# A change to a kernel

A Trainium2 kernel in raw Bass. Each change is traced through the code before it is run; then its result is given, and at the end why.

## The inputs

From the reference program:

~~~python
kernel_name = 'mk_macaron_d1_jaxref_r4_4d23a0'
_drawn_inputs = setup_inputs
def setup_inputs(seed: int=0):
    np.random.seed(seed)
    _w = jnp.asarray
    def _L0_attn_setup():
        import jax, jax.numpy as jnp
        import numpy as np
        EPS = 1e-08
        key = jax.random.key(seed)
        k0, k1, k2, k3 = jax.random.split(key, 4)
        B, S, D = (8, 512, 256)
        scale = 1.0 / np.sqrt(D)
        x = jax.random.normal(k0, (B, S, D), dtype=jnp.float32)
        Wq = jax.random.normal(k1, (D, D), dtype=jnp.float32) * scale
        Wk = jax.random.normal(k2, (D, D), dtype=jnp.float32) * scale
        Wv = jax.random.normal(k3, (D, D), dtype=jnp.float32) * scale
        return {'x': x, 'Wq': Wq, 'Wk': Wk, 'Wv': Wv}
    _L0_attn_in = _L0_attn_setup()
    def _L0_ffn_setup():
        import jax, jax.numpy as jnp
        import numpy as np
        D_MODEL = 256
        H_SHARED = 512
        H_ROUTED = 256
        N_EXPERTS = 8
        TOP_K = 2
        key = jax.random.key(seed)
        ks = jax.random.split(key, 8)
        B, T = (2, 512)
        sc_d = 1.0 / np.sqrt(D_MODEL)
        sc_hs = 1.0 / np.sqrt(H_SHARED)
        sc_hr = 1.0 / np.sqrt(H_ROUTED)
        return {'x': jax.random.normal(ks[0], (B, T, D_MODEL), dtype=jnp.float32), 'router_w': jax.random.normal(ks[1], (N_EXPERTS, D_MODEL), dtype=jnp.float32) * sc_d, 'router_bias': jnp.zeros((N_EXPERTS,), dtype=jnp.float32), 'sw1': jax.random.normal(ks[2], (D_MODEL, H_SHARED), dtype=jnp.float32) * sc_d, 'sw3': jax.random.normal(ks[3], (D_MODEL, H_SHARED), dtype=jnp.float32) * sc_d, 'sw2': jax.random.normal(ks[4], (H_SHARED, D_MODEL), dtype=jnp.float32) * sc_hs, 'ew1': jax.random.normal(ks[5], (N_EXPERTS, D_MODEL, H_ROUTED), dtype=jnp.float32) * sc_d, 'ew2': jax.random.normal(ks[6], (N_EXPERTS, H_ROUTED, D_MODEL), dtype=jnp.float32) * sc_hr}
    _L0_ffn_in = _L0_ffn_setup()
    _d = {'L0_attn_x': _L0_attn_in['x'], 'L0_attn_Wq': _L0_attn_in['Wq'], 'L0_attn_Wk': _L0_attn_in['Wk'], 'L0_attn_Wv': _L0_attn_in['Wv'], 'L0_ffn_router_w': _L0_ffn_in['router_w'], 'L0_ffn_router_bias': _L0_ffn_in['router_bias'], 'L0_ffn_sw1': _L0_ffn_in['sw1'], 'L0_ffn_sw3': _L0_ffn_in['sw3'], 'L0_ffn_sw2': _L0_ffn_in['sw2'], 'L0_ffn_ew1': _L0_ffn_in['ew1'], 'L0_ffn_ew2': _L0_ffn_in['ew2']}
    _x0 = _d['L0_attn_x']
    _d['L0_attn_x'] = jax.random.normal(jax.random.fold_in(jax.random.key(seed), 1), (8, 1024, 256), dtype=_x0.dtype)
    del _x0
    return _d
def setup_inputs(seed=0):
    import zlib
    import numpy as np
    out = dict(_drawn_inputs(seed))
    spreads = {'L0_ffn_router_bias': (0.0, 0.1)}
    factors = {}
    for name, (base, spread) in spreads.items():
        noise = np.random.default_rng([zlib.crc32(name.encode()), seed]).standard_normal(out[name].shape)
        drawn = base * np.exp(spread * noise) if base else spread * noise
        out[name] = jnp.asarray(drawn.astype(out[name].dtype))
    for name, factor in factors.items():
        out[name] = (out[name] * factor).astype(out[name].dtype)
    return out
~~~

## The kernel

This version passes the check below. Parts that the changes do not touch are left out, as marked.

~~~python
from contextlib import ExitStack
import numpy as np
import concourse.bass as bass
from concourse import mybir
F32 = mybir.dt.float32
F32R = mybir.dt.float32r
BF16 = mybir.dt.bfloat16
I32 = mybir.dt.int32
ALU = mybir.AluOpType
ACT = mybir.ActivationFunctionType
AX = mybir.AxisListType
P = 128
B, S, D = 8, 1024, 256
TOKENS = B * S
TILES = TOKENS // P
J = 4
CH = TILES // J
N = J * P
KD = D // P
FS = 512
M = FS // P
E, TOPK = 8, 2
HR = 256
BR = 2 * P
CAP = TOKENS + BR
ROW = D + 8
PAIRS = (TOPK * TOKENS + E * (BR - 1)) // BR
SPARE = E * BR
TURNS = [(PAIRS - i + 3) // 4 for i in range(4)]
LN_EPS, FFT_EPS, GATE_EPS = 1e-5, 1e-8, 1e-9
NF = D // 2
HM = NF - 1
TINY = 1e-30
DVE_A, DVE_T, POOL_T, ACT_T = 84, 36, 20, 8
C_ID, C_TRI, C_ONE, C_RESE, C_RESJ = 0, 128, 256, 384, 416
C_BASE, C_ONE8, C_COL, C_END = 448, 456, 464, 465
def constants():
# ... lines 38 to 63 left out
    sign = ((1.0 - 2.0 * (np.arange(D) % 2)) / D).astype(np.float32).reshape(1, D)
    return {"c_main": c, "c_sign": sign, "c_fwd": fwd, "c_inv": inv, "c_tok": tok.reshape(P, 2 * TILES), "c_fill": fill}
class Tally:
    def __init__(self, eng, sem):
        self.eng, self.sem, self.n, self.reg = eng, sem, 0, 0
    def link(self, ins):
        self.n += 1
        ins.then_inc(self.sem, 1)
    def settle(self):
        self.eng.wait_ge(self.sem, self.reg + self.n)
def run_steps(eng, step, lo, a, b, hi, unroll, tally=None, per_turn=0):
    for s in range(lo, a):
        step(s, s % unroll, s // unroll)
    n0 = tally.n if tally else 0
    with eng.Fori(0, (b - a) // unroll) as i:
        if tally:
            tally.reg = i * per_turn
        for u in range(unroll):
            step(i * unroll + (a + u), (a + u) % unroll, i + a // unroll)
    if tally:
        assert tally.n - n0 == per_turn, (tally.n - n0, per_turn)
        tally.reg = 0
        tally.n = n0 + per_turn * ((b - a) // unroll)
    for s in range(b, hi):
        step(s, s % unroll, s // unroll)
def inside(c, n):
    return not isinstance(c, int) or 0 <= c < n
def atleast(eng, sem, value):
    if not isinstance(value, int) or value > 0:
        eng.wait_ge(sem, value)
def build(nc, x, wq, wk, wv, rw, rb, sw1, sw3, sw2, ew1, ew2, c_main, c_fwd, c_inv, c_tok, c_fill, c_sign, out):
    ctx = ExitStack()
    with ctx:
        def sb(name, shape, dt):
            return ctx.enter_context(nc.sbuf_tensor(name, shape, dt))
        def sem(name):
            return ctx.enter_context(nc.semaphore(name))
        lists = nc.dram_tensor("lists", (E * CAP + SPARE, ROW), F32, kind="Internal").ap()
        results = nc.dram_tensor("results", (2 * TOKENS + 2 * SPARE, D), F32, kind="Internal").ap()
        X = sb("X", [P, TILES, D], F32)
        EW = {(w, h): sb(f"ew{w}_{h}", [P, E * KD * HR], F32R) for w in (1, 2) for h in "hl"}
        gates = sb("gates", [P, 2, TILES], F32)
        cst = sb("cst", [P, C_END], F32)
        tok = sb("tok", [P, 2 * TILES], I32)
        tri_b = sb("tri_b", [P, P], BF16)
        ones_b = sb("ones_b", [P, P], BF16)
        carry = sb("carry", [P, E], F32)
        table = sb("table", [1, 2 * PAIRS + E], I32)
        st = sb("st", [P, 2, J, 6], F32)
        mv = sb("mv", [P, 2, J, 2], F32)
# ... lines 114 to 118 left out
        RW = {h: sb(f"rw{h}", [P, KD, E], F32R) for h in "hl"}
# ... lines 120 to 130 left out
        cursor = {}
        def place(phase, name, shape, dt, at=None):
            size = int(np.prod(shape[1:])) * (2 if dt == BF16 else 4)
            if at is None:
                at = cursor.get(phase, 0)
                cursor[phase] = (at + size + 31) // 32 * 32
            where[name] = at
            assert at + size <= region_size, (phase, name, at + size, region_size)
            return nc.alloc_sbuf_tensor_at(f"{phase}_{name}", shape, dt, offset=region_at + at)
        where = {}
        SW = {(w, h): place("a", f"sw{w}{h}", [P, 2 * FS], F32R) for w in (1, 3, 2) for h in "hl"}
        rows = place("a", "rows", [P, 2, J, ROW], F32)
        small = place("a", "small", [P, 14, J, E], F32)
        XT = {h: place("a", f"xt{h}", [P, 2, KD, N], F32R) for h in "hl"}
        gate_u = place("a", "gate_u", [P, 2, N], F32)
        sig_t = place("a", "sig_t", [E, N], F32)
        U = {h: place("a", f"u{h}", [P, M, N], F32R) for h in "hl"}
        tail_at = where["ul"] + 4 * M * N + 4 * 2 * J * (NF + 1) // 2
        prob = place("a", "prob", [P, J, E], F32, (tail_at + 31) // 32 * 32)
        inc_b = place("a", "inc_b", [P, 2, E, J], BF16, where["prob"] + 4 * J * E)
        slots = place("a", "slots", [P, 2, 2, J], I32, where["inc_b"] + 4 * J * E)
        calc, blocks = small[:, 0:2].rearrange("p a j e -> p (a j) e"), small[:, 2].rearrange("p j e -> p (j e)")
        raw_sw = [{1: place("w", "raw_sw1", [P, 2 * FS], F32, where["rows"]),
                   3: place("w", "raw_sw3", [P, 2 * FS], F32, where["rows"] + 4 * 2 * FS),
                   2: place("w", "raw_sw2", [P, 2 * FS], F32, where["gate_u"])}]
        raw_sw.append({1: raw_sw[0][1], 3: raw_sw[0][3],
                       2: place("w", "raw_sw2_again", [P, 2 * FS], F32, where["rows"] + 2 * 4 * 2 * FS)})
        raw_rw = place("w", "raw_rw", [E, D], F32, where["small"])
        raw_rb = place("w", "raw_rb", [1, J, E], F32, where["small"] + 4 * D)
        raw_ew = {1: place("w", "raw_ew1", [P, E, KD, HR], F32, where["xth"]),
                  2: place("w", "raw_ew2", [P, E, KD, HR], F32, where["uh"])}
        XB = place("b", "xb", [P, 4, 2, ROW], F32, where["rows"])
        XBT = {h: place("b", f"xbt{h}", [P, 4, KD, 2, P], F32R, where["sw1h"] + n * 4 * 4 * KD * BR) for n, h in enumerate("hl")}
        YB = place("b", "yb", [P, 4, 2, D], F32, where["sw1h"] + 2 * 4 * 4 * KD * BR)
        W1 = {h: place("b", f"w1{h}", [P, 3, KD * HR], F32R, where["xth"] + n * 4 * 3 * KD * HR) for n, h in enumerate("hl")}
        HB = place("b", "hb", [P, 2, 2 * HR], F32, where["xth"] + 2 * 4 * 3 * KD * HR)
        HT = {h: place("b", f"ht{h}", [P, 4, KD, BR], F32R, where[f"u{h}"]) for h in "hl"}
        goal = place("b", "goal", [P, 12, 2], I32, where["gate_u"])
        WF = {h: place("t", f"wf{h}", [P, KD, 3, D], F32R) for h in "hl"}
        XA = {h: place("t", f"xa{h}", [P, KD, N], F32R) for h in "hl"}
        FK = place("t", "fk", [P, J, D], F32)
        YG = place("t", "yg", [P, 2, J, D], F32)
        XN = place("t", "xn", [P, J, D], F32)
        SQ = place("t", "sq", [P, 2 * J, D], F32)
        KV = place("t", "kv", [P, J, D], F32)
        PX = place("t", "px", [P, J, D], F32)
        FQ = place("t", "fq", [P, 2, J, D], F32)
        TA = place("t", "ta", [P, J, HM], F32)
        TB = place("t", "tb", [P, J, HM], F32)
        VT = place("t", "vt", [P, 2, N], F32)
        WI = place("t", "wi", [P, 2, D], F32)
        RB = place("t", "rb", [P, 2 * J, NF + 1], F32)
        raw_w = [place("t", f"raw_w{i}", [P, KD, D], F32, where["sq"] + i * 4 * KD * D) for i in range(3)]
        raw_fwd = place("t", "raw_fwd", [P, KD, D], F32, where["sq"] + 3 * 4 * KD * D)
        YF = place("f", "yf", [P, 4, 2, J, D], F32)
        bank = ctx.enter_context(nc.psum_tensor("bank", [P, 8, 512], F32))
        def apart(eng):
            eng.sem_inc(s_passed, 1)
        s_passed = sem("passed")
        s_const, s_small, s_raw, s_raw_e = sem("const_in"), sem("small_ok"), sem("raw_in"), [sem("raw_e1"), sem("raw_e2")]
        s_whi, s_wlo, s_ehi, s_elo, s_rps = sem("w_hi"), sem("w_lo"), sem("e_hi"), sem("e_lo"), sem("router_w_ps")
        s_spare, s_mat, s_mps, s_mhi, s_mlo = sem("spare_rows"), sem("mat_in"), sem("mat_ps"), sem("mat_hi"), sem("mat_lo")
        s_x = [sem("x_in0"), sem("x_in1")]
        s_var, s_rstd = sem("var_ok"), sem("rstd_ok")
        s_xn, s_tps, s_xh, s_xl = sem("xn_ok"), sem("xt_ps"), sem("xt_h"), sem("xt_l")
        s_rt, s_rsig = sem("router_ps"), sem("router_sig")
        s_logit, s_prob, s_mask, s_rank, s_slot = (sem("logits"), sem("prob_ok"), sem("mask_ok"), sem("rank_ps"),
                                                   sem("slots_ok"))
        s_hps, s_sig, s_u, s_uh, s_ul = sem("h_ps"), sem("sig_ok"), sem("u_ok"), sem("u_hi"), sem("u_lo")
        s_ops, s_xout, s_scat, s_gated = sem("o_ps"), sem("x_out"), sem("scattered"), sem("gates_ok")
        s_ends, s_tcol, s_trow, s_table, s_tail = (sem("ends_ok"), sem("table_col"), sem("table_ps"), sem("table_ok"),
                                                   sem("tail_rows"))
        s_xb = [sem(f"xb_in{i}") for i in range(4)]
        s_bps, s_bh, s_bl, s_mm1, s_gelu = sem("xb_ps"), sem("xb_h"), sem("xb_l"), sem("h1_ps"), sem("gelu_ok")
        s_goal, s_w1h, s_w1l, s_hh, s_hl, s_yps, s_yok = sem("goal_ok"), sem("w1_h"), sem("w1_l"), sem("ht_h"), sem("ht_l"), sem("y_ps"), sem("y_ok")
        s_ysc = [sem(f"y_out{i}") for i in range(4)]
        s_yg, s_comb, s_txn, s_full, s_atp, s_ah, s_al = (sem("yg_in"), sem("combined"), sem("a_xn"), sem("shift_added"),
                                                         sem("a_xt_ps"), sem("a_xt_h"), sem("a_xt_l"))
        s_kps, s_vps, s_qps, s_cps, s_ptp = sem("k_ps"), sem("v_ps"), sem("q_ps"), sem("c_ps"), sem("p_t_ps")
        s_ksq, s_kev, s_ksum, s_root = sem("k_squares"), sem("k_out"), sem("k_sum"), sem("inverse")
# ... lines 211 to 220 left out
        YW = [32 * n for n in TURNS]
        block = ctx.enter_context(nc.Block())
        @block.sync
        def _(sp):
            sp.dma_start(cst[:], c_main).then_inc(s_const, 16)
            sp.dma_start(tok[:], c_tok).then_inc(s_const, 16)
            def shared_weights(layer):
                for w, src in ((1, sw1), (3, sw3), (2, sw2)):
                    k = KD if w != 2 else M
                    sp.dma_start(raw_sw[layer][w][:].rearrange("p (k n) -> p k n", k=k),
                                 src.rearrange("(k p) n -> p k n", p=P)).then_inc(s_raw, 16)
# ... lines 232 to 238 left out
            fill = c_fill.bitcast(F32)
            sp.dma_start(lists[E * CAP:E * CAP + SPARE, :], fill[SPARE:2 * SPARE, :]).then_inc(s_spare, 16)
            def load_x(c, par, half):
                atleast(sp, s_x[par], half * 16)
                sp.dma_start(X[:, bass.ds(c * J, J), :], x_d[:, bass.ds(c * J, J), :]).then_inc(s_x[par], 16)
            run_steps(sp, load_x, 0, 2, CH, CH, 2)
            def phase_b(layer):
                sp.wait_ge(s_ends, layer + 1)
                for e in range(E):
                    end = sp.value_load(table[0:1, 2 * PAIRS + e:2 * PAIRS + e + 1], min_val=e * CAP,
                                        max_val=e * CAP + TOKENS)
                    sp.dma_start(lists[bass.ds(end, BR), :], fill[e * BR:(e + 1) * BR, :]).then_inc(s_tail, 16)
                sp.wait_ge(s_spare, 16)
                sp.wait_ge(s_table, layer + 1)
                sp.wait_ge(s_tail, E * 16 * (layer + 1))
                sp.wait_ge(s_scat, 2 * J * 16 * CH * (layer + 1))
                p0 = PAIRS * layer
                def step(n, slot, q):
                    atleast(sp, s_goal, n + (p0 - 3) if not isinstance(n, int) or n >= 4 else 0)
                    row = sp.value_load(table[0:1, bass.ds(n, 1)], min_val=0, max_val=E * CAP + SPARE - BR)
                    sp.dma_start(XB[:, slot, :, :],
                                 lists[bass.ds(row, BR), :].rearrange("(b p) r -> p b r", p=P)).then_inc(s_xb[slot], 16)
                run_steps(sp, step, 0, 4, PAIRS - 3, PAIRS, 4)
            def results_in(layer):
                for i in range(4):
                    sp.wait_ge(s_ysc[i], YW[i] * (layer + 1))
            phase_b(0)
            results_in(0)
            for i, src in enumerate((wk, wv, wq)):
                sp.dma_start(raw_w[i][:], src.rearrange("(k p) n -> p k n", p=P)).then_inc(s_mat, 16)
            sp.dma_start(raw_fwd[:], c_fwd.rearrange("(k p) n -> p k n", p=P)).then_inc(s_mat, 16)
            sp.dma_start(WI[:], c_inv.rearrange("(k p) n -> p k n", p=P)).then_inc(s_mat, 16)
            def load_results(c, par, half):
                atleast(sp, s_comb, c)
                for k in range(2):
                    sp.dma_start(YG[:, k, :, :], res_d[:, k, bass.ds(c * J, J), :]).then_inc(s_yg, 16)
            run_steps(sp, load_results, 0, 2, CH, CH, 2)
            sp.wait_ge(s_comb, CH)
            sp.wait_ge(s_atp, CH)
            shared_weights(1)
            phase_b(1)
            results_in(1)
            def load_last(c, slot, q):
                atleast(sp, s_fc, c - 3)
                for k in range(2):
                    sp.dma_start(YF[:, slot, k, :, :], res_d[:, k, bass.ds(c * J, J), :]).then_inc(s_f[slot], 16)
            sp.wait_ge(s_yok, 2 * PAIRS)
            run_steps(sp, load_last, 0, 4, CH, CH, 4)
            sp.wait_ge(s_store, 16 * CH)
        @block.gpsimd
        def _(pool):
            ch = Tally(pool, s_pool)
            def rstd_of(q, count, chunk=None):
                pool.wait_ge(s_var, count)
                apart(pool)
# ... lines 294 to 308 left out
            def steps_a(layer):
                g0, v0 = CH * layer, 2 * CH * layer
                def step(s, par, half):
                    if inside(s + 3, CH):
                        rstd_of(1 - par, s + (v0 + 4))
                    if inside(s + 1, CH):
                        c, g, q = s + 1, s + (g0 + 1), 1 - par
                        pool.wait_ge(s_slot, g + 1)
                        for k in range(TOPK):
                            atleast(pool, s_scat, g * 128 + 64 * k)
                            ch.link(pool.tensor_copy(rows[:, q, :, D:D + 1].bitcast(I32),
                                                     tok[:, bass.ds(c * J + k * TILES, J)].unsqueeze(2)))
                            ch.settle()
                            apart(pool)
                            for j in range(J):
                                pool.indirect_dma_start(
                                    out=lists, out_offset=bass.IndirectOffsetOnAxis(ap=slots[:, q, k, j:j + 1], axis=0),
                                    in_=rows[:, q, j, :], in_offset=None).then_inc(s_scat, 16)
                return step
            def phase_b(layer):
                def step(n, u, q):
                    pool.wait_ge(s_yok, n + (PAIRS * layer + 1))
                    apart(pool)
                    for blk in range(2):
                        pool.indirect_dma_start(
                            out=results,
                            out_offset=bass.IndirectOffsetOnAxis(ap=goal[:, u, blk:blk + 1], axis=0),
                            in_=YB[:, u % 4, blk, :], in_offset=None).then_inc(s_ysc[u % 4], 16)
                run_steps(pool, step, 0, 12, PAIRS - 11, PAIRS, 12)
# ... lines 338 to 342 left out
                def power_sum(lo):
                    part = SQ[:, lo:lo + J]
                    return pool.tensor_tensor(part[:, :, 1:NF], part[:, :, 1:NF], part[:, :, NF + 1:], ALU.add)
# ... lines 346 to 386 left out
        def _(act):
            def copy(o, i):
                return act.activation(o, i, ACT.Copy)
            def shared_weights(layer):
                act.wait_ge(s_raw, 128 + 48 * layer)
                for w in (1, 3, 2):
                    copy(SW[w, "h"][:], raw_sw[layer][w][:]).then_inc(s_whi, 1)
            def router_weights():
                act.wait_ge(s_rps, 1)
                copy(RW["h"][:], bank[:, 7, 0:KD * E].rearrange("p (k e) -> p k e", k=KD)).then_inc(s_whi, 1)
            def steps_a(layer):
                g0, v0 = CH * layer, 2 * CH * layer
                def sigmoid_gate(s, m):
                    n = s * M + (g0 * M + m)
                    act.wait_ge(s_hps, n + 1)
                    atleast(act, s_ul, n - 1)
                    act.activation(gate_u[:, m % 2, :], bank[:, 2 + 2 * (m % 2), :], ACT.Sigmoid).then_inc(s_sig, 1)
                def high_u(s, m):
                    n = s * M + (g0 * M + m)
                    act.wait_ge(s_u, n + 1)
                    if m == 0:
                        atleast(act, s_ops, s * 2 + 2 * g0)
                    copy(U["h"][:, m, :], gate_u[:, m % 2, :]).then_inc(s_uh, 1)
                def step(s, par, half):
                    now, nxt, far = inside(s, CH), inside(s + 1, CH), inside(s + 2, CH)
                    if now:
                        high_u(s, 0)
                        high_u(s, 1)
                        sigmoid_gate(s, 2)
                        high_u(s, 2)
                    if nxt:
                        act.wait_ge(s_rt, s + (g0 + 2))
                        atleast(act, s_logit, s + (g0 + 1))
                        act.activation(sig_t[:], bank[0:E, 6, :], ACT.Sigmoid).then_inc(s_rsig, 1)
                    if now:
                        sigmoid_gate(s, 3)
                    if nxt:
                        act.wait_ge(s_logit, s + (g0 + 2))
                        atleast(act, s_gated, s + (g0 + 1))
                        copy(prob[:].rearrange("p j e -> p (j e)"), bank[:, 7, 0:J * E]).then_inc(s_prob, 1)
                    if far:
                        act.wait_ge(s_rstd, s + (v0 + 3))
                        atleast(act, s_scat, s * 128 + 128 * (g0 + 1) if now else 128 * g0)
                        for j in range(J):
                            ins = act.activation(rows[:, par, j, 0:D],
                                                 X[:, bass.ds((s + 2) * J + j, 1), :].rearrange("p a d -> p (a d)"),
                                                 ACT.Identity, bias=shift[:, par, j:j + 1], scale=rstd[:, par, j:j + 1])
                        ins.then_inc(s_xn, 1)
                    if now:
                        high_u(s, 3)
                    if nxt:
                        sigmoid_gate(s + 1, 0)
                        sigmoid_gate(s + 1, 1)
                    if far:
                        act.wait_ge(s_tps, s + (g0 + 3))
                        copy(XT["h"][:, par, :, :], bank[:, 0:2, :]).then_inc(s_xh, 1)
                act.wait_ge(s_wlo, 4 + 3 * layer)
                act.wait_ge(s_elo, 8)
                return step
            def expert_weights():
                for w in (1, 2):
                    act.wait_ge(s_raw_e[w - 1], 16)
                    raw = raw_ew[w][:].rearrange("p e k n -> p (e k n)")
                    for i in range(0, E * KD * HR, 1024):
                        copy(EW[w, "h"][:, i:i + 1024], raw[:, i:i + 1024]).then_inc(s_ehi, 1)
            def phase_b(layer):
                p0 = PAIRS * layer
                def rows_high(s, u):
                    act.wait_ge(s_bps, s + (p0 + 3))
                    atleast(act, s_mm1, s + (p0 - 1))
                    copy(XBT["h"][:, (u + 2) % 4].rearrange("p k b t -> p (k b t)"),
                         bank[:, 1 - u % 2, :]).then_inc(s_bh, 1)
                def weight_high(s, u):
                    e = act.value_load(table[0:1, bass.ds(s + (PAIRS + 2), 1)], min_val=0, max_val=E - 1)
                    atleast(act, s_mm1, s + p0)
                    copy(W1["h"][:, (u + 2) % 3], EW[1, "h"][:].rearrange("p (e n) -> p e n", e=E)[:, bass.ds(e, 1), :]
                         .rearrange("p a n -> p (a n)")).then_inc(s_w1h, 1)
                def step(s, u, q):
                    par = u % 2
                    if isinstance(s, int) and s < 0:
                        weight_high(s, u)
                        rows_high(s, u)
                    elif inside(s + 2, PAIRS):
                        rows_high(s, u)
                        weight_high(s, u)
                    if inside(s, PAIRS):
                        act.wait_ge(s_mm1, s + (p0 + 1))
                        atleast(act, s_hl, s + (p0 - 1))
                        act.activation(HB[:, par], bank[:, 2 + par, :], ACT.Gelu).then_inc(s_gelu, 1)
                        act.wait_ge(s_gelu, s + (p0 + 1))
                        atleast(act, s_yps, s + (p0 - 3))
                        copy(HT["h"][:, u % 4].rearrange("p m t -> p (m t)"), HB[:, par]).then_inc(s_hh, 1)
                act.wait_ge(s_table, layer + 1)
                act.wait_ge(s_hps, M * CH * (layer + 1))
                run_steps(act, step, -2, 12, PAIRS - 11, PAIRS, 12)
# ... lines 482 to 518 left out
                    ca.settle()
                    ca.link(act.activation(inverse, inverse, ACT.Ln, bias=fft_eps[:, 0:1]))
                    ca.settle()
                    act.activation(inverse, inverse, ACT.Exp, scale=-1.0).then_inc(s_root, 1)
                if far:
                    act.wait_ge(s_rstd, s + (CH + 3))
                    atleast(act, s_atp, s + 2)
                    for j in range(J):
                        ins = act.activation(XN[:, j, :],
                                             X[:, bass.ds((s + 2) * J + j, 1), :].rearrange("p a d -> p (a d)"),
                                             ACT.Identity, bias=shift[:, par, j:j + 1],
                                             scale=rstd[:, par, j:j + 1])
                    ins.then_inc(s_txn, 1)
            shared_weights(0)
            router_weights()
            expert_weights()
            run_steps(act, steps_a(0), -2, 2, CH - 2, CH, 2)
            phase_b(0)
            act.wait_ge(s_mat, 80)
            for i in range(3):
                for k in range(KD):
                    act.wait_ge(s_mps, 2 * i + k + 1)
                    copy(WF["h"][:, k, i, :], bank[:, 2 * i + k, 0:D]).then_inc(s_mhi, 1)
            ca = Tally(act, s_act)
            run_steps(act, attention, -2, 4, CH - 2, CH, 2, ca, ACT_T)
            act.wait_ge(s_qps, CH)
            shared_weights(1)
            attention(CH, 0, CH // 2)
            step_a = steps_a(1)
            step_a(-2, 0, -1)
            step_a(-1, 1, -1)
            attention(CH + 1, 1, CH // 2)
            act.wait_ge(s_aps, 2 * CH)
            run_steps(act, step_a, 0, 2, CH - 2, CH, 2)
            phase_b(1)
            def add_shift(c, par, half):
                for j in range(J):
                    t = c * J + j
                    xt = X[:, bass.ds(t, 1), :].rearrange("p a d -> p (a d)")
                    ins = act.activation(xt, xt, ACT.Identity, bias=shift_a[:, bass.ds(t, 1)])
                ins.then_inc(s_full, 1)
            act.wait_ge(s_xout, 4 * CH)
            run_steps(act, add_shift, 0, 2, CH, CH, 2)
            def store(c, par, half):
                act.wait_ge(s_fc, c + 1)
                act.dma_start(out_d[:, bass.ds(c * J, J), :], X[:, bass.ds(c * J, J), :]).then_inc(s_store, 16)
            run_steps(act, store, 0, 2, CH, CH, 2)
        @block.tensor
        def _(pe):
            def three(o, a, b, first, last):
                pe.matmul(o, a("h"), b("h"), start=first, stop=False)
                pe.matmul(o, a("h"), b("l"), start=False, stop=False)
                return pe.matmul(o, a("l"), b("h"), start=False, stop=last)
            def router_weights():
                pe.wait_ge(s_raw, 128)
                pe.wait_ge(s_const, 32)
                for k in range(KD):
                    ins = pe.transpose(bank[:, 7, k * E:(k + 1) * E], raw_rw[:, k * P:(k + 1) * P], ident[0:E, 0:E])
                ins.then_inc(s_rps, 1)
                pe.matmul(bank[:, 6, 0:J * E], ones_f[0:1, :], raw_rb[:].rearrange("p j e -> p (j e)"),
                          start=True, stop=True).then_inc(s_rps, 1)
            def steps_a(layer):
                g0 = CH * layer
                def transposes(c, par):
                    g = c + g0
                    if layer and isinstance(c, int) and c == 2:
                        pe.wait_ge(s_aout, 2 * CH)
                    pe.wait_ge(s_xn, g + 1)
                    atleast(pe, s_xl, g)
                    atleast(pe, s_xout, (g - 2) * 2)
                    for k in range(KD):
                        for j in range(J):
                            ins = pe.transpose(bank[:, k, j * P:(j + 1) * P], rows[:, par, j, k * P:(k + 1) * P], ident)
                    ins.then_inc(s_tps, 1)
                def router(c, par):
                    g = c + g0
                    pe.wait_ge(s_xl, g + 1)
                    atleast(pe, s_xout, g * 2 - 3)
                    for k in range(KD):
                        ins = three(bank[0:E, 6, :], lambda h: RW[h][:, k, :], lambda h: XT[h][:, par, k, :],
                                    k == 0, k == KD - 1)
                    ins.then_inc(s_rt, 1)
                def probabilities(c, par):
                    g = c + g0
                    pe.wait_ge(s_rsig, g + 1)
                    atleast(pe, s_slot, g)
                    apart(pe)
                    for j in range(J):
                        ins = pe.transpose(bank[:, 7, j * E:(j + 1) * E], sig_t[:, j * P:(j + 1) * P], ident[0:E, 0:E])
                    ins.then_inc(s_logit, 1)
                def ranks(c, par):
                    g = c + g0
                    pe.wait_ge(s_mask, g + 1)
                    pe.matmul(bank[:, 7, 64:64 + J * E], tri_b[:], inc_b[:, 0].rearrange("p e j -> p (e j)"),
                              start=True, stop=False)
                    pe.matmul(bank[:, 7, 64:64 + J * E], ones_b[:], inc_b[:, 1].rearrange("p e j -> p (e j)"),
                              start=False, stop=True)
                    pe.matmul(bank[:, 7, 128:128 + E], ones_b[:], inc_b[:, 1, :, J - 1], start=True,
                              stop=True).then_inc(s_rank, 1)
                def hidden(c, par, m):
                    n = c * M + (g0 * M + m)
                    atleast(pe, s_u, n - 1)
                    for w, o in ((1, 2 + 2 * (m % 2)), (3, 3 + 2 * (m % 2))):
                        for k in range(KD):
                            ins = three(bank[:, o, :], lambda h: SW[w, h][:, k * FS + m * P:k * FS + (m + 1) * P],
                                        lambda h: XT[h][:, par, k, :], k == 0, k == KD - 1)
                    ins.then_inc(s_hps, 1)
# ... lines 626 to 641 left out
                def table_rows():
                    pe.wait_ge(s_tcol, layer + 1)
                    for i in range(2):
                        ins = pe.transpose(bank[0:1, 7, 256 + i * PAIRS:256 + (i + 1) * PAIRS], blocks[0:PAIRS, i:i + 1],
                                           ident[0:PAIRS, 0:PAIRS])
                    ins.then_inc(s_trow, 1)
                def step(s, par, half):
                    now, nxt, far = inside(s, CH), inside(s + 1, CH), inside(s + 2, CH)
                    if now:
                        hidden(s, par, 2)
                    if isinstance(s, int) and s == CH - 1:
                        table_rows()
                    if nxt:
# ... lines 655 to 669 left out
            def phase_b(layer):
                p0 = PAIRS * layer
                def load_expert(s, par):
                    pe.reg_load(offset[par], table[0:1, bass.ds(s + PAIRS, 1)])
                def weights_at(par):
                    return pe.snap(offset[par], min_val=0, max_val=E - 1)
                def expert(w, h, e, lo, n):
                    v = EW[w, h][:].rearrange("p (e n) -> p e n", e=E)
                    return v[:, bass.ds(e, 1), lo:lo + n].rearrange("p a n -> p (a n)")
                def step(s, u, q):
                    par = u % 2
                    if inside(s + 2, PAIRS):
                        slot = (u + 2) % 4
                        pe.wait_ge(s_xb[slot], (q * 3 + (u + 2) // 4) * 16 + (YW[slot] // 2 * layer + 16))
                        atleast(pe, s_bl, s + (p0 + 1))
                        if isinstance(s, int) and s == -1:
                            pe.wait_ge(s_xout, 2 * CH * (layer + 1))
                        for k in range(KD):
                            for blk in range(2):
                                ins = pe.transpose(bank[:, 1 - par, (2 * k + blk) * P:(2 * k + blk + 1) * P],
                                                   XB[:, slot, blk, k * P:(k + 1) * P], ident)
                        ins.then_inc(s_bps, 1)
                    if inside(s - 2, PAIRS):
                        before = weights_at(par)
                    if inside(s, PAIRS):
                        pe.wait_ge(s_bl, s + (p0 + 1))
                        pe.wait_ge(s_w1h, s + (p0 + 1))
                        pe.wait_ge(s_w1l, s + (p0 + 1))
                        atleast(pe, s_gelu, s + (p0 - 1))
                        for m in range(KD):
                            for k in range(KD):
                                ins = three(bank[:, 2 + par, m * BR:(m + 1) * BR],
                                            lambda h: W1[h][:, u % 3, k * HR + m * P:k * HR + (m + 1) * P],
                                            lambda h: XBT[h][:, u % 4, k].rearrange("p b t -> p (b t)"),
                                            k == 0, k == KD - 1)
                        ins.then_inc(s_mm1, 1)
                    if inside(s - 1, PAIRS):
                        load_expert(s - 1, 1 - par)
                    if inside(s - 2, PAIRS):
                        pe.wait_ge(s_hl, s + (p0 - 1))
                        atleast(pe, s_yok, s + (p0 - 3))
                        for blk in range(2):
                            for m in range(KD):
                                ins = three(bank[:, 6 + par, blk * D:(blk + 1) * D],
                                            lambda h: HT[h][:, (u + 2) % 4, m, blk * P:(blk + 1) * P],
                                            lambda h: expert(2, h, before, m * HR, HR), m == 0, m == KD - 1)
                        ins.then_inc(s_yps, 1)
                pe.wait_ge(s_table, layer + 1)
                offset = [pe.alloc_register(f"expert_{layer}_{par}") for par in range(2)]
                run_steps(pe, step, -2, 12, PAIRS - 11, PAIRS + 2, 12)
            def attention_weights():
                pe.wait_ge(s_mat, 80)
                for i in range(3):
                    for m in range(KD):
                        for k in range(KD):
                            ins = pe.matmul(bank[:, 2 * i + m, 0:D], raw_w[i][:, k, m * P:(m + 1) * P],
                                            raw_fwd[:, k, :], start=(k == 0), stop=(k == KD - 1))
                        ins.then_inc(s_mps, 1)
            def attention(s, par, half):
                prev, now, nxt, old = inside(s - 1, CH), inside(s, CH), inside(s + 1, CH), inside(s - 2, CH)
                def spectrum(i, to):
                    for j in range(J):
                        for k in range(KD):
                            ins = three(bank[:, to + j // 2, (j % 2) * D:(j % 2 + 1) * D],
                                        lambda h: XA[h][:, k, j * P:(j + 1) * P], lambda h: WF[h][:, k, i, :],
                                        k == 0, k == KD - 1)
                    return ins
                if now:
                    if isinstance(s, int) and s == 0:
                        pe.wait_ge(s_mlo, 2)
                    pe.wait_ge(s_al, s + 1)
                    atleast(pe, s_qev, s)
                    spectrum(0, 2).then_inc(s_kps, 1)
                if old:
                    pe.wait_ge(s_p, s - 1)
                    atleast(pe, s_aout, s * 2 - 4)
                    for r in range(2):
                        for j in range(J):
                            ins = pe.transpose(bank[:, r, j * P:(j + 1) * P], FQ[:, par, j, r * NF:(r + 1) * NF], ident)
                    ins.then_inc(s_ptp, 1)
                if now:
                    atleast(pe, s_vused, s)
                    spectrum(1, 4).then_inc(s_vps, 1)
                if now:
                    pe.wait_ge(s_kev, s + 1)
                    spectrum(2, 2).then_inc(s_qps, 1)
                if nxt:
                    pe.wait_ge(s_txn, s + 2)
                    atleast(pe, s_ph, s - 1)
# ... lines 759 to 774 left out
                if old:
# ... lines 776 to 778 left out
                    for half_ in range(2):
                        for i in range(2):
                            j = 2 * half_ + i
                            for r in range(2):
                                ins = pe.matmul(bank[:, half_, i * D:(i + 1) * D], VT[:, r, j * P:(j + 1) * P],
                                                WI[:, r, :], start=(r == 0), stop=(r == 1))
                        ins.then_inc(s_aps, 1)
            router_weights()
# ... lines 787 to 802 left out
        def _(dve):
            ch = Tally(dve, s_dve)
            def low(o, v, h):
                return dve.tensor_tensor(o, v, h.bitcast(F32), ALU.subtract)
            def bc(a, n):
                return a.to_broadcast(n)
            def stats(c, par):
                for j in range(J):
                    ch.link(dve.bn_stats(st[:, par, j, :], X[:, bass.ds(c * J + j, 1), :].rearrange("p a d -> p (a d)")))
                ch.settle()
                apart(dve)
                for j in range(J):
                    ins = dve.bn_aggr(mv[:, par, j, :], st[:, par, j, :])
                ins.then_inc(s_var, 1)
            def shared_weights(layer):
                if layer:
                    dve.wait_ge(s_kvd, CH)
                for i, w in enumerate((1, 3, 2)):
                    dve.wait_ge(s_whi, 4 * layer + i + 1)
                    low(SW[w, "l"][:], raw_sw[layer][w][:], SW[w, "h"][:]).then_inc(s_wlo, 1)
            def router_weights():
                dve.wait_ge(s_whi, 4)
                low(RW["l"][:], bank[:, 7, 0:KD * E].rearrange("p (k e) -> p k e", k=KD), RW["h"][:]).then_inc(s_wlo, 1)
                dve.wait_ge(s_rps, 2)
                ch.link(dve.tensor_copy(bias_r[:].rearrange("p j e -> p (j e)"), bank[:, 6, 0:J * E]))
            def steps_a(layer):
                g0 = CH * layer
                flat = "p j e -> p (j e)"
                (sel, gt, eq, rk, msk, cnt, pick2, slotv, prod2) = (small[:, 0], small[:, 1], small[:, 2], small[:, 3],
                                                                    small[:, 4], small[:, 5], small[:, 6:8],
                                                                    small[:, 8], small[:, 9:11])
                m8, few = small[:, 11], small[:, 12].rearrange(flat)
                gsum = small[:, 13].rearrange(flat)
                res_e, res_j = cst[:, C_RESE:C_RESE + J * E], cst[:, C_RESJ:C_RESJ + J * E]
                def route(c):
# ... lines 838 to 912 left out
                def hidden(s, m):
                    n = s * M + (g0 * M + m)
                    gu = gate_u[:, m % 2, :]
                    dve.wait_ge(s_sig, n + 1)
                    ch.link(dve.tensor_tensor(gu, gu, bank[:, 2 + 2 * (m % 2), :], ALU.mult))
                    ch.settle()
                    dve.tensor_tensor(gu, gu, bank[:, 3 + 2 * (m % 2), :], ALU.mult).then_inc(s_u, 1)
                def low_u(s, m):
                    n = s * M + (g0 * M + m)
                    dve.wait_ge(s_uh, n + 1)
                    low(U["l"][:, m, :], gate_u[:, m % 2, :], U["h"][:, m, :]).then_inc(s_ul, 1)
                def expert_ends():
                    ch.settle()
                    dve.tensor_copy(table[:, 2 * PAIRS:2 * PAIRS + E], carry[0:1, :]).then_inc(s_ends, 1)
                def block_table():
                    n8, m, nb, cb, past = calc[:, 0], calc[:, 1].bitcast(I32), calc[:, 2], calc[:, 3], calc[:, 4:6]
                    sums, left, col = calc[:, 6, 0:2], calc[:, 7, 0:1], cst[:, C_COL:C_COL + 1]
                    ch.settle()
# ... lines 931 to 952 left out
                def table_out():
                    dve.wait_ge(s_trow, layer + 1)
                    dve.tensor_copy(table[:, 0:2 * PAIRS], bank[0:1, 7, 256:256 + 2 * PAIRS]).then_inc(s_table, 1)
                def step(s, par, half):
# ... lines 957 to 968 left out
                    if now:
                        low_u(s, 0)
                        low_u(s, 1)
                        if isinstance(s, int) and s == CH - 1:
                            block_table()
                        hidden(s, 2)
                        low_u(s, 2)
                        hidden(s, 3)
                        if isinstance(s, int) and s == CH - 1:
                            table_out()
                    if nxt:
# ... lines 980 to 982 left out
                    if nxt:
                        hidden(s + 1, 0)
                        places(s + 1, 1 - par)
                        if isinstance(s, int) and s + 2 == CH:
                            expert_ends()
                        hidden(s + 1, 1)
# ... lines 989 to 1000 left out
            def phase_b(layer):
                p0 = PAIRS * layer
                dve.wait_ge(s_table, layer + 1)
                dve.wait_ge(s_hps, M * CH * (layer + 1))
                def rows_low(s, u):
                    flat = "p k b t -> p (k b t)"
                    dve.wait_ge(s_bh, s + (p0 + 3))
                    low(XBT["l"][:, (u + 2) % 4].rearrange(flat), bank[:, 1 - u % 2, :],
                        XBT["h"][:, (u + 2) % 4].rearrange(flat)).then_inc(s_bl, 1)
                def weight_low(s, u):
                    e = dve.value_load(table[0:1, bass.ds(s + (PAIRS + 2), 1)], min_val=0, max_val=E - 1)
                    atleast(dve, s_mm1, s + p0)
                    dve.tensor_copy(W1["l"][:, (u + 2) % 3], EW[1, "l"][:].rearrange("p (e n) -> p e n", e=E)
                                    [:, bass.ds(e, 1), :].rearrange("p a n -> p (a n)")).then_inc(s_w1l, 1)
                def step(s, u, q):
                    par, slot = u % 2, (u + 2) % 4
                    if isinstance(s, int) and s < 0:
                        weight_low(s, u)
                        rows_low(s, u)
                    elif inside(s + 2, PAIRS):
                        rows_low(s, u)
                        weight_low(s, u)
                    if inside(s, PAIRS):
                        dve.wait_ge(s_hh, s + (p0 + 1))
                        low(HT["l"][:, u % 4].rearrange("p m t -> p (m t)"), HB[:, par],
                            HT["h"][:, u % 4].rearrange("p m t -> p (m t)")).then_inc(s_hl, 1)
                    if inside(s - 2, PAIRS):
                        dve.wait_ge(s_yps, s + (p0 - 1))
                        atleast(dve, s_ysc[slot], (q * 3 + ((u + 2) // 4 - 1)) * 32 + YW[slot] * layer)
                        dve.tensor_copy(YB[:, slot].rearrange("p b d -> p (b d)"), bank[:, 6 + par, :]).then_inc(s_yok, 1)
                    if inside(s + 2, PAIRS):
                        dve.tensor_copy(goal[:, (u + 2) % 12, :], XB[:, slot, :, D].bitcast(I32)).then_inc(s_goal, 1)
                run_steps(dve, step, -2, 12, PAIRS - 11, PAIRS + 2, 12)
            def attention(s, par, half, meanwhile=None):
# ... lines 1035 to 1115 left out
            for i in range(3):
                for k in range(KD):
                    dve.wait_ge(s_mhi, 2 * i + k + 1)
                    ch.link(low(WF["l"][:, k, i, :], bank[:, 2 * i + k, 0:D], WF["h"][:, k, i, :]))
            ch.settle()
            dve.nop().then_inc(s_mlo, 2)
            run_steps(dve, attention, -2, 4, CH - 2, CH, 2, ch, DVE_T)
            def next_layer():
                shared_weights(1)
                step = steps_a(1)
                step(-3, 1, -2)
                return step
# ... lines 1128 to 1151 left out
_INS = ["L0_attn_x", "L0_attn_Wq", "L0_attn_Wk", "L0_attn_Wv", "L0_ffn_router_w", "L0_ffn_router_bias", "L0_ffn_sw1",
        "L0_ffn_sw3", "L0_ffn_sw2", "L0_ffn_ew1", "L0_ffn_ew2"]
def kernel(**inputs):
    import concourse.bacc as bacc
    from concourse.bass_utils import run_bass_kernel_spmd
    nc = bacc.Bacc("TRN2", target_bir_lowering=False, num_devices=1)
    data = {f"in_{n}": np.ascontiguousarray(inputs[n]) for n in _INS}
    data.update({f"in_{n}": a for n, a in constants().items()})
    args = {n: nc.dram_tensor(n, a.shape, mybir.dt.from_np(a.dtype), kind="ExternalInput").ap() for n, a in data.items()}
    out = nc.dram_tensor("out_0", (B, S, D), F32, kind="ExternalOutput").ap()
    build(nc, *(args[f"in_{n}"] for n in _INS), args["in_c_main"], args["in_c_fwd"], args["in_c_inv"], args["in_c_tok"],
          args["in_c_fill"], args["in_c_sign"], out)
    return run_bass_kernel_spmd(nc, [data], core_ids=[0]).results[0]["out_0"]
~~~

## The check

Each version is built for the chip and then run in the instruction-level simulator with its race detector on. The run must end, and the outputs must be finite and agree with the reference within bounds. A version can fail by a data race, a semaphore race, a deadlock, NaN or inf, wrong values, a read of memory that it has not written, or a refusal by the build. The simulator fills memory that was never written with NaN and refuses most reads of bytes that still belong to an earlier tile.

## Change 1, to the kernel above

~~~diff
--- before.py
+++ after.py
@@ -163,9 +163,12 @@
         XBT = {h: place("b", f"xbt{h}", [P, 4, KD, 2, P], F32R, where["sw1h"] + n * 4 * 4 * KD * BR) for n, h in enumerate("hl")}
         YB = place("b", "yb", [P, 4, 2, D], F32, where["sw1h"] + 2 * 4 * 4 * KD * BR)
         W1 = {h: place("b", f"w1{h}", [P, 3, KD * HR], F32R, where["xth"] + n * 4 * 3 * KD * HR) for n, h in enumerate("hl")}
-        HB = place("b", "hb", [P, 2, 2 * HR], F32, where["xth"] + 2 * 4 * 3 * KD * HR)
+        HB = place("b", "hb", [P, 2, 2 * HR], F32, where["gate_u"])
         HT = {h: place("b", f"ht{h}", [P, 4, KD, BR], F32R, where[f"u{h}"]) for h in "hl"}
-        goal = place("b", "goal", [P, 12, 2], I32, where["gate_u"])
+        goal = place("b", "goal", [P, 12, 2], I32, where["small"])
+        at = [where["xth"] + (6 + i) * 4 * KD * HR for i in range(2)] + [where["sig_t"], where["ul"] + 4 * M * N]
+        raw_w = [place("b", f"raw_w{i}", [P, KD, D], F32, at[i]) for i in range(3)]
+        raw_fwd = place("b", "raw_fwd", [P, KD, D], F32, at[3])
         WF = {h: place("t", f"wf{h}", [P, KD, 3, D], F32R) for h in "hl"}
         XA = {h: place("t", f"xa{h}", [P, KD, N], F32R) for h in "hl"}
         FK = place("t", "fk", [P, J, D], F32)
@@ -180,8 +183,6 @@
         VT = place("t", "vt", [P, 2, N], F32)
         WI = place("t", "wi", [P, 2, D], F32)
         RB = place("t", "rb", [P, 2 * J, NF + 1], F32)
-        raw_w = [place("t", f"raw_w{i}", [P, KD, D], F32, where["sq"] + i * 4 * KD * D) for i in range(3)]
-        raw_fwd = place("t", "raw_fwd", [P, KD, D], F32, where["sq"] + 3 * 4 * KD * D)
         YF = place("f", "yf", [P, 4, 2, J, D], F32)
         bank = ctx.enter_context(nc.psum_tensor("bank", [P, 8, 512], F32))
         def apart(eng):
@@ -263,15 +264,16 @@
                 for i in range(4):
                     sp.wait_ge(s_ysc[i], YW[i] * (layer + 1))
             phase_b(0)
-            results_in(0)
             for i, src in enumerate((wk, wv, wq)):
                 sp.dma_start(raw_w[i][:], src.rearrange("(k p) n -> p k n", p=P)).then_inc(s_mat, 16)
             sp.dma_start(raw_fwd[:], c_fwd.rearrange("(k p) n -> p k n", p=P)).then_inc(s_mat, 16)
-            sp.dma_start(WI[:], c_inv.rearrange("(k p) n -> p k n", p=P)).then_inc(s_mat, 16)
+            results_in(0)
             def load_results(c, par, half):
                 atleast(sp, s_comb, c)
                 for k in range(2):
                     sp.dma_start(YG[:, k, :, :], res_d[:, k, bass.ds(c * J, J), :]).then_inc(s_yg, 16)
+                if isinstance(c, int) and c == 0:
+                    sp.dma_start(WI[:], c_inv.rearrange("(k p) n -> p k n", p=P)).then_inc(s_mat, 16)
             run_steps(sp, load_results, 0, 2, CH, CH, 2)
             sp.wait_ge(s_comb, CH)
             sp.wait_ge(s_atp, CH)
@@ -534,7 +536,6 @@
             expert_weights()
             run_steps(act, steps_a(0), -2, 2, CH - 2, CH, 2)
             phase_b(0)
-            act.wait_ge(s_mat, 80)
             for i in range(3):
                 for k in range(KD):
                     act.wait_ge(s_mps, 2 * i + k + 1)
@@ -718,7 +719,7 @@
                 offset = [pe.alloc_register(f"expert_{layer}_{par}") for par in range(2)]
                 run_steps(pe, step, -2, 12, PAIRS - 11, PAIRS + 2, 12)
             def attention_weights():
-                pe.wait_ge(s_mat, 80)
+                pe.wait_ge(s_mat, 64)
                 for i in range(3):
                     for m in range(KD):
                         for k in range(KD):
@@ -737,6 +738,7 @@
                 if now:
                     if isinstance(s, int) and s == 0:
                         pe.wait_ge(s_mlo, 2)
+                        pe.wait_ge(s_mat, 80)
                     pe.wait_ge(s_al, s + 1)
                     atleast(pe, s_qev, s)
                     spectrum(0, 2).then_inc(s_kps, 1)
~~~

### Trace

1. The diff, hunk by hunk.
 - Layout, phase b: `HB` moves to `where["gate_u"]`, `goal` to `where["small"]`. `raw_w` and `raw_fwd` move from phase t (on `SQ`) to phase b, at `xth`+12288, `xth`+14336, `sig_t` and `ul`+8192.
 - The old phase t placements go.
 - SP: the four raw loads come before `results_in(0)`. The `WI` load moves into `load_results` at c == 0. All five still increment `s_mat`.
 - ACT: `act.wait_ge(s_mat, 80)` goes.
 - PE: `attention_weights` waits for 64 instead of 80.
 - PE: `attention` at s == 0 gains `pe.wait_ge(s_mat, 80)`.

2. Byte map, relative to the region. `SW` fills 0..24576, `rows` 24576..33024, `small` ..34816, `xth` ..43008, `xtl` ..51200, `gate_u` ..55296, `sig_t` ..57344, `uh` ..65536, `ul` ..73728, and `prob` starts at 75808.
 In phase b, `W1` h and l take 34816..47104 and `HT` takes 57344..73728.
 New placements: `raw_w0` 47104..49152, `raw_w1` 49152..51200, `HB` 51200..55296, `raw_w2` 55296..57344, `raw_fwd` 73728..75776, `goal` 33024..33120. No two phase b tensors overlap, and `raw_fwd` stops 32 bytes below `prob`. The region already holds `slots`, which ends at 76128, so there is room.

3. Can `HB` overwrite `gate_u` while DVE still reads it in `low_u(15, 3)`? ACT's first Gelu follows `act.wait_ge(s_mm1, s + (p0 + 1))`. PE increments `s_mm1` after `pe.wait_ge(s_bl, ...)`, and `s_bl` comes from `rows_low` in DVE's `phase_b`, after the whole of phase a on that engine. The Trainium skill's page on TensorE states that the VectorE queue is strict FIFO. The readers in `high_u` are on ACT itself, and their results feed `low_u` through `s_uh`. The `s_bl` wait closes this for both layers.

4. Does `goal` hit live data in `small`? Its 96 bytes cover `n8`, `m` and `nb` of `calc`, while `blocks` begins at 33280. DVE writes `goal` only after `dve.wait_ge(s_table, layer + 1)`. `table_out` waits for `s_trow`, and PE increments that after `s_tcol`, so the table was already computed. Part of `block_table` is left out, but `table_out` follows it on the same engine.
 Afterwards `XN` (32768..36864) covers `goal`. ACT's first `XN` write waits for `s_rstd` at 17 on statistics of the next layer. Those lines are partly left out. The printed `load_results` comes after `results_in(0)`, hence after every scatter that reads `goal`, and combining needs that `YG` data. In the last layer `YF` ends at 32768, below `goal`. No fault appears on the printed lines.

5. May the early raw DMAs overwrite `XT` or `sig_t`? PAIRS is 18424 // 256 = 71. SP's last phase b trip, n = 70, waits for `s_goal` at 67. A `goal` copy follows `rows_low` on DVE, whose `phase_b` began with `dve.wait_ge(s_hps, M * CH * (layer + 1))`, that is 64. All 64 hidden groups on PE had then finished reading `XT`. PE issues the `sig_t` transposes for the same chunks earlier, and matmuls complete in program order. The upper `raw_ew1` bytes were consumed before `XT` was built. At 73728 no phase a or b tensor lies beneath `raw_fwd`. The `s_goal` and `s_hps` waits close these writes.

6. Does dropping 80 expose PSUM or `WF`? PE writes banks 0 to 5 in `attention_weights` after its phase b. At s = 70 it waited for `s_bl` at 71, so ACT and DVE have read banks 0 and 1. At s = 72, `pe.wait_ge(s_hl, s + (p0 - 1))` gives 71, so every Gelu has read banks 2 and 3. Banks 4 and 5 belong to finished hidden groups. `WF` occupies 0..12288, on `XBT`; its last PE reads precede `s_mps`, for which ACT still waits. `YB` at 16384 is outside `WF`, so in-flight scatters are untouched. These orders hold without `s_mat`.

7. Is `WI` (69632..71680) safe over `HT` l? It is issued after `results_in(0)`, which waits for 576, 576, 576 and 544 on the four `s_ysc` semaphores. Each scatter followed `s_yok`, which followed `s_yps`, the last PE read of `HT`. Its reader comes after the new wait for 80 at s == 0. In `run_steps(..., 0, 2, CH, CH, 2)` c == 0 is a Python integer, so exactly one `WI` load is issued, and 80 is reachable. Nothing here blocks.

8. Which increments can meet the wait for 64? PE says `pe.wait_ge(s_mat, 64)`, meant for `raw_w0`, `raw_w1`, `raw_w2` and `raw_fwd`, 16 each. `WI` is a fifth DMA on `s_mat`. Between the fourth and fifth, SP runs `results_in(0)`, `atleast(sp, s_comb, 0)`, which emits no wait, and two `YG` loads. `results_in(0)` waits only on `s_ysc`, raised by Pool's scatters of `YB`. No scatter depends on `s_mat` or on a raw load having landed.
 So SP may issue `WI` while, say, `raw_fwd` is incomplete and PE stands at its wait. Three raw loads give 48 and `WI` gives 16: 64 is met with `raw_fwd` missing.

9. Might queue order rescue it? All five are SP DMAs. The Trainium skill's page on DMA says completion is not FIFO per issuing engine, and that two DMAs in flight sharing one semaphore can satisfy a wait before the earlier one has landed. The intervening scatters make the bad timing unlikely but order nothing, as they neither wait for `s_mat` nor are waited for by the raw loads.
 The old code waited for 80, the total of all five, so any completion order was sound. Elsewhere the kernel guards the same point: `load_x` has `atleast(sp, s_x[par], half * 16)` before reusing a semaphore, although the `X` chunks are disjoint. The `WI` load has no such wait on `s_mat`, nor on anything PE does after passing 64.

10. Could a PE signal order `WI` after the wait for 64? The last signals needed by `results_in(0)` are `s_yps` at 71, raised in PE's phase b. `attention_weights` needs `WF` inputs and feeds `s_mps`, and SP reads no such semaphore before `WI`. The increment and the wait are therefore unordered, and the suspicion stands.

11. Remaining places: ACT loses its `s_mat` wait but reads only `bank`, behind `s_mps`. PE's raw matmuls use the same shapes and SBUF operands. The next overwriters of the raw areas (`KV`, `PX`, `FQ`, `RB`) belong to attention, partly left out; the printed spectra run on PE after `attention_weights`.

12. Weighing: the moved buffers hold up through `s_bl`, `s_hl`, `s_hps` and `s_ysc`. The fault is `s_mat`, a wait for 64 of 80 with the fifth increment unordered against it. It lies in the ordering on every schedule, while a stale `raw_fwd` read needs rare timing. The forecast is a semaphore race report at `pe.wait_ge(s_mat, 64)`.

Verdict before the run: it fails with a semaphore race (chance of passing: 8 in 100).

### Result

The version failed with a semaphore race.

~~~text
SemaphoreRace: SP (I-495) increments semaphore 112:mat_in from 64 to 80 and is not ordered after PE (I-8891)'s wait for it >= 64, which can be met by SP (I-485) (incremented it to 16), SP (I-486) (incremented it to 32), SP (I-487) (incremented it to 48), SP (I-488) (incremented it to 64) and also by SP (I-486) (incremented it to 32), SP (I-487) (incremented it to 48), SP (I-488) (incremented it to 64) and this update: on hardware the wait may pass after either.
~~~

## Trying a fix

Steps 8 to 10 found this fault: SP's `WI` load is I-495, the increment to 80, and PE's `wait_ge(s_mat, 64)` is I-8891. SP must wait for the four counted increments before issuing `WI`; this needs no further semaphore and keeps the early loads.

~~~diff
--- before.py
+++ after.py
@@ -274,4 +274,5 @@
                     sp.dma_start(YG[:, k, :, :], res_d[:, k, bass.ds(c * J, J), :]).then_inc(s_yg, 16)
                 if isinstance(c, int) and c == 0:
+                    sp.wait_ge(s_mat, 64)
                     sp.dma_start(WI[:], c_inv.rearrange("(k p) n -> p k n", p=P)).then_inc(s_mat, 16)
             run_steps(sp, load_results, 0, 2, CH, CH, 2)
~~~

With the SP wait for 64, the `WI` increment comes after all four increments that PE's wait counts, so 64 means every raw load has landed. Those loads were issued earlier and depend on nothing later, so no deadlock arises, and the total stays 80. The remaining risk is a memory race in left-out attention lines over the moved `goal`, `raw_fwd` or `HB`, which the first message may have hidden. The printed orders make that unlikely. Chance of passing: 88 in 100.

The patched version passed the check.

The run confirms that waiting on SP for the four raw loads removes the race and that 80 stays reachable; it was not run on a chip. The patch cures the fault. SP now issues neither `WI` nor the `YG` loads from c == 1 on before all four raw loads have landed. The moved buffers passed together; no hunk was tested alone, and the printed lines show no other place to mend.

## Why change 1 failed

The deciding rule is the check's: an increment that a wait does not count, and that can stand in for one it counts, must be ordered after that wait, or after the increments that the wait counted. Before the change PE waited for 80, the total of all five loads, so no increment was left over to stand in for another.

A chip could be harmed: the Trainium skill's DMA page says completion is not FIFO per issuing engine and reports stale reads when in-flight DMAs share a semaphore. PE could then multiply by a raw matrix not yet loaded. The intervening scatters make that timing improbable; it was not run.

The trace in hindsight. The forecast was right and its cause is the real one. Step 8 decided it; its example leaves out `raw_fwd`, while the message's second way to 64 leaves out I-485, and the same arithmetic holds for either. Step 10's "`attention_weights` needs `WF` inputs" holds only if it means the matrices from which `WF` is made: that function reads `raw_w` and `raw_fwd`, and ACT and DVE fill `WF` from its banks afterwards. Its conclusion stands. Step 9 named both orders that would serve, a wait on `s_mat` before the `WI` load and an order after PE's wait. Step 10 looked only for the second; the patched version supplies the first.

The recounted byte map, `PAIRS` = 71 and the 576 and 544 totals agree with the code. Steps 4 and 11 rested partly on left-out lines. The patched version keeps the moved buffers and passes, which settles those doubts for the simulator only. The trace named no second fault.

To carry over. When a wait is lowered to a part of a semaphore's total because one DMA was moved later, check whether that DMA's increment can replace an earlier load's: unless it is ordered after the wait, or after the increments that the wait counts, it needs such an order or its own semaphore.
